# A change to a kernel

A Trainium2 kernel in raw Bass. Each change is traced through the code before it is run; then its result is given, and at the end why.

## The inputs

The reference program's inputs, by name, type and shape:

~~~text
x: float32 [256, 512]
src: int32 [4096]
dst: int32 [4096]
edge_weight: float32 [4096]
L0_gnn_W: float32 [512, 512]
L0_gnn_b: float32 [512]
L0_gnn_diffusion_weights: float32 [4]
L0_ffn_gw1: float32 [512, 256]
L0_ffn_gb1: float32 [256]
L0_ffn_gw2: float32 [256, 8]
L0_ffn_gb2: float32 [8]
L0_ffn_we1: float32 [8, 512, 1024]
L0_ffn_be1: float32 [8, 1024]
L0_ffn_we2: float32 [8, 1024, 512]
L0_ffn_be2: float32 [8, 512]
L1_gnn_weight: float32 [512, 512]
L1_gnn_bias: float32 [512]
L1_ffn_Wr: float32 [8, 512]
L1_ffn_W1: float32 [8, 64, 512]
L1_ffn_W2: float32 [8, 512, 64]
L2_gnn_alpha: float32 [1]
L2_gnn_beta: float32 [1]
L2_gnn_sigma: float32 [1]
L2_ffn_Wg: float32 [512, 16]
L2_ffn_bg: float32 [16]
L2_ffn_We: float32 [16, 512, 512]
L2_ffn_be: float32 [16, 512]
L3_gnn_W: float32 [512, 1024]
L3_gnn_b: float32 [512]
L3_ffn_Wr: float32 [512, 8]
L3_ffn_br: float32 [8]
L3_ffn_W1: float32 [8, 512, 64]
L3_ffn_b1: float32 [8, 64]
L3_ffn_W2: float32 [8, 64, 512]
L3_ffn_b2: float32 [8, 512]
~~~

## The kernel

This version passes the check below. Parts that the changes do not touch are left out, as marked.

~~~python
from contextlib import ExitStack
import concourse.bass as bass
from concourse import mybir
ALU = mybir.AluOpType
ACT = mybir.ActivationFunctionType
F32 = mybir.dt.float32
F32R = mybir.dt.float32r
BF16 = mybir.dt.bfloat16
I32 = mybir.dt.int32
U32 = mybir.dt.uint32
AX_X = mybir.AxisListType.X
P = 128
N = 256
NT = N // P
D = 512
DC = D // P
EDGES = 4096
EC = EDGES // P
EU = 4
HU = 8
EXPERTS = 8
H0 = 1024
HC = H0 // P
LN_EPS = 1e-5
NORM_FLOOR = 1e-12
DIFFUSION_STEPS = 3
SMOOTH_STEPS = 10
GATES2 = 16
def build(nc, x, src, dst, edge_weight, L0_gnn_W, L0_gnn_b, L0_gnn_diffusion_weights, L0_ffn_gw1, L0_ffn_gb1,
# ... lines 30 to 33 left out
    with ExitStack() as ctx:
        def sb(name, shape, dt=F32):
            return ctx.enter_context(nc.sbuf_tensor(name, shape, dt))
        sems = {}
        def sig(name):
            if name not in sems:
                sems[name] = ctx.enter_context(nc.semaphore(name))
            return sems[name]
# ... lines 42 to 44 left out
        GIVEN = {
# ... lines 46 to 55 left out
        def at(stage, name, n):
            given = GIVEN[name]
            return sig(name), n + sum(k for s, k in given.items() if every.index(s) < every.index(stage))
        X = sb("X", [P, NT, D])
# ... lines 60 to 65 left out
        other = halves[:, 1]
        cur = sb("cur", [P, NT, D])
        acc = sb("acc", [P, NT, D])
# ... lines 69 to 89 left out
        spread = sb("spread", [EXPERTS, D])
        edge_i = sb("edge_i", [P, 2, EC], I32)
        edge_f = sb("edge_f", [P, 2, EC])
        ew = sb("ew", [P, EC])
        ew_hi = sb("ew_hi", [P, EC], F32R)
        ew_lo = sb("ew_lo", [P, EC])
        hot_sr = sb("hot_sr", [P, EU, N], F32R)
        hot_dw = sb("hot_dw", [P, EU, 2 * N], F32R)
        cnt = sb("cnt", [P, NT, N])
        adj = sb("adj", [P, NT, N])
        adj_sum = sb("adj_sum", [P, NT])
        adj_inv = sb("adj_inv", [P, NT])
        adj_last = sb("adj_last", [P, NT])
        wgt = sb("wgt", [P, NT, N])
        wgtT = sb("wgtT", [P, NT, N])
        mean_w = sb("mean_w", [P, NT, N])
        deg_inv = sb("deg_inv", [P, N])
        diff_w = sb("diff_w", [P, DIFFUSION_STEPS + 1])
        bias_rows = sb("bias_rows", [70, P])
        bias_cols = sb("bias_cols", [P, 70])
        gb2_b = sb("gb2_b", [P, EXPERTS])
        br_b = sb("br_b", [P, EXPERTS])
        bg_b = sb("bg_b", [P, GATES2])
        be2_sb = sb("be2_sb", [EXPERTS, D])
        b2_sb = sb("b2_sb", [EXPERTS, D])
        b0_b = sb("b0_b", [P, D])
# ... lines 116 to 138 left out
        cw = sb("cw", [P, NT, EXPERTS])
        cwT = sb("cwT", [EXPERTS, N])
        chosen = sb("chosen", [P, NT, EXPERTS], BF16)
        slot = sb("slot", [P, NT, EXPERTS])
        before = sb("before", [P, 4, 4 + EXPERTS])
        plan = sb("plan", [P, 2, EXPERTS], I32)
        off_diag = sb("off_diag", [P, NT, N])
        norm_diag = sb("norm_diag", [P, NT, P])
        cross = supT[:, 0:2, :]
        sim = supT[:, 2:4, :]
        sup = sb("sup", [P, NT, N])
        loopT = sb("loopT", [P, NT, N])
        loop = sb("loop", [P, NT, N])
        loopTs = sb("loopTs", [P, NT, N])
        twoT = sb("twoT", [P, NT, N])
        sc = sb("sc", [P, 16])
        norm = sb("norm", [P, NT])
        r2 = sb("r2", [P, NT])
        rb = sb("rb", [P, NT])
        meanT = sb("meanT", [P, DC])
        pick = sb("pick", [P, 8], U32)
        w0 = sb("w0", [P, DC, D])
# ... lines 161 to 170 left out
        hot_s, hot_d = hots[:, 0], hots[:, 1]
# ... lines 172 to 176 left out
        PS = ctx.enter_context(nc.psum_tensor("PS", [P, 8, 512], F32))
        TR, OUT, SMALL, HID0, HID = 0, 2, 4, 4, 6
        YB, GB = 6, 7
        block = ctx.enter_context(nc.Block())
        @block.sync
        def _(sp):
            def load(to, of, name):
                sp.dma_start(to, of).then_inc(sig(name), 16)
            def load_expert(e, u):
                load(we1_ring[u], L0_ffn_we1[bass.ds(e, 1)].rearrange("a (c p) n -> p (a c) n", p=P), f"ld_we1_slot{u}")
                load(we2_ring[u], L0_ffn_we2[bass.ds(e, 1)].rearrange("a (k p) n -> p (a k) n", p=P), f"ld_we2_slot{u}")
            load(X[:], x.rearrange("(t p) d -> p t d", p=P), "ld_x")
            load(edge_i[:, 0, :], src.rearrange("(p j) -> p j", p=P), "ld_edges")
            load(edge_i[:, 1, :], dst.rearrange("(p j) -> p j", p=P), "ld_edges")
            load(w0[:], L0_gnn_W.rearrange("(c p) n -> p c n", p=P), "ld_w0")
            load(b0_b[:], L0_gnn_b.partition_broadcast(P), "ld_b0")
            load(diff_w[:], L0_gnn_diffusion_weights.partition_broadcast(P), "ld_b0")
            load(bias_rows[0:64, :], L0_ffn_be1.rearrange("e (k p) -> (e k) p", p=P), "ld_bias_rows")
            load(bias_rows[64:66, :], L0_ffn_gb1.rearrange("(k p) -> k p", p=P), "ld_bias_rows")
            load(bias_rows[66:70, :], L3_ffn_b1.rearrange("(a e) f -> a (e f)", a=4), "ld_bias_rows")
            load(gw1[:], L0_ffn_gw1.rearrange("(c p) n -> p c n", p=P), "ld_gate0")
            load(gw2[:], L0_ffn_gw2.rearrange("(c p) n -> p c n", p=P), "ld_gate0")
            load(gb2_b[:], L0_ffn_gb2.partition_broadcast(P), "ld_gate0")
            load(be2_sb[:], L0_ffn_be2, "ld_be2")
            load(ew[:], edge_weight.rearrange("(p j) -> p j", p=P), "ld_ew")
            load_expert(0, 0)
# ... lines 203 to 216 left out
            for c in range(DC):
                load(w2_raw[:, c, :].rearrange("p (e f) -> p e f", e=EXPERTS),
                     L1_ffn_W2[:, c * P:(c + 1) * P, :].rearrange("e p f -> p e f"), "ld_w2_raw")
            sp.wait_ge(sig("counted"), 1)
            load_expert(1, 1)
            with sp.Fori(1, EXPERTS // 2) as g:
# ... lines 223 to 246 left out
        def _(pool):
            g = nc.gpsimd
            g.iota(iota[:], [[1, N]], base=0, channel_multiplier=0,
                   allow_small_or_imprecise_dtypes=True).then_inc(sig("const_iota"), 1)
            g.memset(ident[:], 0.0).then_inc(sig("pool_fill"), 1)
            g.memset(ones[:], 1.0).then_inc(sig("pool_fill"), 1)
# ... lines 253 to 256 left out
            def inverse_std(s):
                for t in range(NT):
                    pool.wait_ge(*at(s, "var", t + 1))
                    g.tensor_scalar(rstd[:, t:t + 1], mv[:, t, 1:2], LN_EPS, None, ALU.add).then_inc(sig("var_eps"), 1)
                    pool.wait_ge(sig("var_eps"), NT * every.index(s) + t + 1)
                    g.tensor_tensor(rstd[:, t:t + 1], rstd[:, t:t + 1], neg_half[:, t:t + 1],
                                    ALU.pow).then_inc(sig("rstd"), 1)
            inverse_std("G0")
            g.iota(iota8[:], [[1, EXPERTS]], base=0, channel_multiplier=0,
                   allow_small_or_imprecise_dtypes=True).then_inc(sig("const_iota"), 1)
            g.memset(ones_b[:], 1.0).then_inc(sig("const_upto"), 1)
            g.memset(before[:], 0.0).then_inc(sig("const_upto"), 1)
            pool.wait_ge(sig("const_upto"), 1)
            g.affine_select(out=upto[:], in_=ones_b[:], compare_op=ALU.is_ge, fill=0.0, base=0,
# ... lines 271 to 280 left out
            for t in range(NT):
                g.affine_select(out=off_diag[:, t, :], in_=off_diag[:, t, :], compare_op=ALU.not_equal, fill=0.0,
                                base=t * P, pattern=[[-1, N]], channel_multiplier=1).then_inc(sig("const_mask"), 1)
            for s in ("F0", "G1", "F1", "G2"):
                inverse_std(s)
            pool.wait_ge(sig("G2_sumsq"), NT)
# ... lines 287 to 292 left out
        def _(dve):
            v = nc.vector
            own = [0]
            def done(ins):
                own[0] += 1
                ins.then_inc(sig("dve_own"), 1)
                dve.wait_ge(sig("dve_own"), own[0])
            def norm_tile(s, t):
                done(v.bn_stats(bn[:, t, :], X[:, t, :]))
                v.bn_aggr(mv[:, t, :], bn[:, t, :]).then_inc(sig("var"), 1)
                dve.wait_ge(*at(s, "rstd", t + 1))
                v.tensor_scalar(xn[:, t, :], X[:, t, :], mv[:, t, 0:1], rstd[:, t:t + 1],
                                ALU.subtract, ALU.mult).then_inc(sig("xn"), 1)
            def top2(s, t, bias, softmax_of_two):
                dve.wait_ge(*at(s, "logits", t + 1))
                of = PS[:, SMALL + t, 0:EXPERTS]
                if bias is None:
                    done(v.tensor_copy(lg[:, t, 0:EXPERTS], of))
                else:
                    done(v.tensor_tensor(lg[:, t, 0:EXPERTS], of, bias[:], ALU.add))
                done(v.max(mx[:, t, :], lg[:, t, 0:EXPERTS]))
                v.tensor_scalar(neg_m[:, t:t + 1], mx[:, t, 0:1], -1.0, None, ALU.mult).then_inc(sig("neg_m"), 1)
                dve.wait_ge(*at(s, "exp", t + 1))
                done(v.reciprocal(rs[:, t:t + 1], sm[:, t:t + 1]))
                done(v.tensor_scalar(sw[:, t, :], ex[:, t, 0:EXPERTS], rs[:, t:t + 1], None, ALU.mult))
                done(v.max(m2[:, t, :], sw[:, t, :]))
                if softmax_of_two:
                    v.tensor_tensor(gap[:, t:t + 1], m2[:, t, 1:2], m2[:, t, 0:1],
                                    ALU.subtract).then_inc(sig("F0_gap"), 1)
                done(v.max_index(ix[:, t, :], m2[:, t, :], sw[:, t, :]))
                done(v.tensor_copy(ixf[:, t, :], ix[:, t, 0:2]))
                if softmax_of_two:
                    done(v.tensor_scalar(chosen[:, t, :], iota8[:], ixf[:, t, 0:1], None, ALU.is_equal))
                    v.scalar_tensor_tensor(chosen[:, t, :], in0=iota8[:], scalar=ixf[:, t, 1:2], in1=chosen[:, t, :],
                                           op0=ALU.is_equal, op1=ALU.add).then_inc(sig("F0_chosen"), 1)
                    dve.wait_ge(sig("F0_gap_exp"), t + 1)
                    done(v.tensor_scalar(pw[:, t, 0:1], gap[:, t:t + 1], 1.0, None, ALU.add))
                    done(v.reciprocal(pw[:, t, 0:1], pw[:, t, 0:1]))
                    done(v.tensor_tensor(pw[:, t, 1:2], pw[:, t, 0:1], gap[:, t:t + 1], ALU.mult))
                    weight = pw
                else:
                    weight = m2
                v.tensor_scalar(cwa[:, t, :], iota8[:], ixf[:, t, 0:1], weight[:, t, 0:1], ALU.is_equal, ALU.mult)
                done(v.tensor_scalar(cwb[:, t, :], iota8[:], ixf[:, t, 1:2], weight[:, t, 1:2],
                                     ALU.is_equal, ALU.mult))
                v.tensor_tensor(cw[:, t, :], cwa[:, t, :], cwb[:, t, :], ALU.add).then_inc(sig("cw"), 1)
            def take_cwT(s, t):
                dve.wait_ge(*at(s, "cwT_ps", t + 1))
                v.tensor_copy(cwT[:, t * P:(t + 1) * P], PS[0:EXPERTS, SMALL + t, 0:P]).then_inc(sig("cwT"), 1)
            def take_support(s):
                dve.wait_ge(*at(s, "supT_ps", 1))
                v.tensor_copy(supT[:, 0:2, :], PS[:, TR, :]).then_inc(sig("supT0"), 1)
            dve.wait_ge(sig("ld_x"), 16)
            for t in range(NT):
                norm_tile("G0", t)
            dve.wait_ge(sig("ld_edges"), 32)
            dve.wait_ge(sig("const_iota"), 1)
            done(v.tensor_copy(edge_f[:], edge_i[:]))
            ends8 = edge_f[:].rearrange("p s (g u) -> p s g u", u=HU)
            hot_s8 = hot_s.rearrange("p (g u) n -> p g u n", u=HU)
            hot_d8 = hot_d.rearrange("p (g u) n -> p g u n", u=HU)
            with dve.Fori(0, EC // HU) as i:
                for u in range(HU):
                    v.tensor_scalar(hot_s8[:, bass.ds(i, 1), u], iota[:], ends8[:, 0, bass.ds(i, 1), u], None,
                                    ALU.is_equal)
                    v.tensor_scalar(hot_d8[:, bass.ds(i, 1), u], iota[:], ends8[:, 1, bass.ds(i, 1), u], None,
                                    ALU.is_equal).then_inc(sig("hot"), 1)
            dve.wait_ge(sig("ld_b0"), 32)
            for t in range(NT):
                dve.wait_ge(sig("G0_h"), t + 1)
                v.tensor_tensor(cur[:, t, :], PS[:, OUT + t, :], b0_b[:], ALU.add).then_inc(sig("G0_cur"), 1)
            dve.wait_ge(sig("counted"), 1)
            for t in range(NT):
                v.tensor_copy(cnt[:, t, :], PS[:, 4 + t, 0:N]).then_inc(sig("cnt"), 1)
            dve.wait_ge(sig("cntT"), 1)
            for t in range(NT):
                ins = v.tensor_tensor(adj[:, t, :], cnt[:, t, :], PS[:, 6 + t, 0:N], ALU.add)
            done(ins)
            for t in range(NT):
                ins = v.tensor_scalar(adj[:, t, :], adj[:, t, :], 1.0, 0.0, ALU.min, ALU.add,
                                      accum_out=adj_sum[:, t:t + 1])
            done(ins)
            for t in range(NT):
                v.tensor_tensor(adj[:, t, t * P:(t + 1) * P], adj[:, t, t * P:(t + 1) * P], ident[:],
                                ALU.add).then_inc(sig("adj"), 1)
            done(v.tensor_scalar(adj_inv[:], adj_sum[:], 1.0, 1.0, ALU.add, ALU.max))
            done(v.reciprocal(adj_inv[:], adj_inv[:]))
            v.tensor_scalar(adj_last[:], adj_inv[:], diff_w[:, DIFFUSION_STEPS:DIFFUSION_STEPS + 1], None, ALU.mult)
            for t in range(NT):
                ins = v.tensor_scalar(acc[:, t, :], cur[:, t, :], diff_w[:, 0:1], None, ALU.mult)
            done(ins)
            for k in range(1, DIFFUSION_STEPS):
                z = (cur, other)[k % 2]
                for t in range(NT):
                    dve.wait_ge(sig("G0_step"), NT * (k - 1) + t + 1)
                    v.tensor_scalar(z[:, t, :], PS[:, (TR, OUT)[k % 2] + t, :], adj_inv[:, t:t + 1], None,
                                    ALU.mult).then_inc(sig("G0_cur"), 1)
                dve.wait_ge(sig("G0_cur"), NT * (k + 1))
                for t in range(NT):
                    ins = v.scalar_tensor_tensor(acc[:, t, :], in0=z[:, t, :], scalar=diff_w[:, k:k + 1],
                                                 in1=acc[:, t, :], op0=ALU.mult, op1=ALU.add)
                done(ins)
            for t in range(NT):
                dve.wait_ge(sig("G0_step"), NT * (DIFFUSION_STEPS - 1) + t + 1)
                done(v.scalar_tensor_tensor(acc[:, t, :], in0=PS[:, (TR, OUT)[DIFFUSION_STEPS % 2] + t, :],
                                            scalar=adj_last[:, t:t + 1], in1=acc[:, t, :], op0=ALU.mult, op1=ALU.add))
                done(v.scalar_tensor_tensor(X[:, t, :], in0=acc[:, t, :], scalar=0.0, in1=X[:, t, :],
                                            op0=ALU.max, op1=ALU.add))
                norm_tile("F0", t)
            dve.wait_ge(sig("bias_ps"), 1)
            v.tensor_copy(bias_cols[:], PS[:, 7, 256:326]).then_inc(sig("bias_cols"), 1)
            dve.wait_ge(sig("ld_gate0"), 48)
            dve.wait_ge(sig("const_iota"), 2)
            for t in range(NT):
                top2("F0", t, gb2_b, True)
            dve.wait_ge(sig("F0_place"), 1)
            place = PS[:, GB, 0:NT * EXPERTS].rearrange("p (t e) -> p t e", t=NT)
            done(v.tensor_tensor(slot[:], place, chosen[:], ALU.mult))
            done(v.tensor_scalar(slot[:], slot[:], -1.0, None, ALU.add))
            def pick_tokens(e):
                for t in range(NT):
                    ins = v.tensor_scalar(pickT[:, t, :], iota[:, 0:P], slot[:, t, bass.ds(e, 1)], None, ALU.is_equal)
                ins.then_inc(sig("F0_pickT"), 1)
            pick_tokens(0)
            done(v.tensor_scalar(before[:, 0, 4:4 + EXPERTS], PS[:, GB, 2 * EXPERTS:3 * EXPERTS], float(P), None,
                                 ALU.is_gt))
            v.tensor_copy(plan[:, 0, :], before[:, 0, 4:4 + EXPERTS])
            done(v.tensor_tensor(before[:, 1, 4:4 + EXPERTS], before[:, 0, 3:3 + EXPERTS],
                                 before[:, 0, 2:2 + EXPERTS], ALU.add))
            for k in range(1, 3):
                done(v.tensor_tensor(before[:, k + 1, 4:4 + EXPERTS], before[:, k, 4:4 + EXPERTS],
                                     before[:, k, 4 - 2 ** k:4 - 2 ** k + EXPERTS], ALU.add))
            v.tensor_copy(plan[:, 1, :], before[:, 3, 4:4 + EXPERTS]).then_inc(sig("F0_plan"), 1)
            dve.wait_ge(sig("ld_ew"), 16)
            done(v.tensor_copy(ew_hi[:], ew[:]))
# ... lines 428 to 431 left out
            def weighted(g):
                for u in range(EU):
                    v.tensor_scalar(hot_sr[:, u, :], iota[:], ends[:, 0, bass.ds(g, 1), u], None, ALU.is_equal)
                    v.tensor_scalar(hot_dw[:, u, 0:N], iota[:], ends[:, 1, bass.ds(g, 1), u],
                                    hi[:, bass.ds(g, 1), u], ALU.is_equal, ALU.mult)
                    v.tensor_scalar(hot_dw[:, u, N:2 * N], iota[:], ends[:, 1, bass.ds(g, 1), u],
                                    lo[:, bass.ds(g, 1), u], ALU.is_equal, ALU.mult).then_inc(sig("hotw"), 1)
            for t in range(NT):
                take_cwT("F0", t)
            for t in range(NT):
                dve.wait_ge(*at("F0", "out", t + 1))
                ins = v.tensor_tensor(X[:, t, :], PS[:, OUT + t, :], X[:, t, :], ALU.add)
            ins.then_inc(sig("F0_added"), 1)
            weighted(0)
            dve.wait_ge(sig("F0_plan"), 1)
            def add_block(e):
                for t in range(NT):
                    ins = v.scalar_tensor_tensor(X[:, t, :], in0=PS[:, OUT + t, :], scalar=cw[:, t, bass.ds(e, 1)],
                                                 in1=X[:, t, :], op0=ALU.mult, op1=ALU.add)
                return ins
            def add_expert(e):
                dve.wait_ge(sig("F0_scattered"), e + 1)
                dve.wait_ge(sig("F0_added"), e + 1)
                add_block(e).then_inc(sig("F0_added"), 1)
            def expert(e, first=False, last=False):
                second = dve.value_load(plan[0:1, 0, bass.ds(e, 1)], min_val=0, max_val=1)
                s = dve.value_load(plan[0:1, 1, bass.ds(e, 1)], min_val=0, max_val=EXPERTS)
                if not last:
                    dve.wait_ge(sig("F0_gath_ps"), e * 2 + 2)
                    pick_tokens(e + 1)
                if not first:
                    add_expert(e - 1)
                dve.wait_ge(sig("F0_y"), e + 1)
                dve.wait_ge(sig("F0_y_hi"), e + 1)
                v.tensor_tensor(y_lo[:], PS[:, YB, :], y_hi[:].bitcast(F32), ALU.subtract).then_inc(sig("F0_y_lo"), 1)
                with dve.If(second > 0):
                    for t in range(NT):
                        ins = v.tensor_scalar(pickT2[:, t, :], iota[:, P:2 * P], slot[:, t, bass.ds(e, 1)], None,
                                              ALU.is_equal)
                    ins.then_inc(sig("second_dve"), 1)
                    dve.wait_ge(sig("second_pe"), s * 5 + 5)
                    dve.wait_ge(sig("F0_added"), e + 1)
                    add_block(e).then_inc(sig("second_dve"), 1)
                    dve.wait_ge(sig("second_dve"), s * 2 + 2)
                    v.memset(touched, 0.0)
                if not last:
                    dve.wait_ge(sig("hotw_used"), e * EU + EU)
                    weighted(e + 1)
# ... lines 480 to 482 left out
            expert(EXPERTS - 1, last=True)
            dve.wait_ge(sig("hotw_used"), EC)
            for t in range(NT):
                ins = v.tensor_copy(wgt[:, t, :], PS[:, TR + t, 0:N])
            done(ins)
            for t in range(NT):
                v.tensor_tensor(wgt[:, t, :], PS[:, TR + t, N:2 * N], wgt[:, t, :], ALU.add).then_inc(sig("wgt"), 1)
            add_expert(EXPERTS - 1)
            dve.wait_ge(sig("F0_added"), EXPERTS + 1)
            for t in range(NT):
                norm_tile("G1", t)
# ... lines 494 to 511 left out
            def small_experts(s, bias):
                top2(s, 0, bias, False)
                take_cwT(s, 0)
                top2(s, 1, bias, False)
                for t in range(NT):
                    if t:
                        take_cwT(s, t)
                    dve.wait_ge(*at(s, "spread", t + 1))
                    dve.wait_ge(*at(s, "act", t + 1))
                    hidden = wide[:, t * DC:(t + 1) * DC, 0:P]
                    v.tensor_tensor(hidden, hidden, PS[:, TR + t, :].rearrange("p (k n) -> p k n", k=DC),
                                    ALU.mult).then_inc(sig("hid"), 1)
# ... lines 524 to 562 left out
            for t in range(NT):
                v.tensor_scalar(acc[:, t, :], xn[:, t, :], rb[:, t:t + 1], None, ALU.mult).then_inc(sig("G2_const"), 1)
            dve.wait_ge(sig("G2_loopT"), NT)
            for t in range(NT):
# ... lines 567 to 569 left out
            for t in range(NT):
                dve.wait_ge(sig("G2_const_ps"), t + 1)
                v.scalar_tensor_tensor(spare[:, t, :], in0=PS[:, OUT + t, :], scalar=r2[:, t:t + 1],
                                       in1=acc[:, t, :], op0=ALU.mult, op1=ALU.add).then_inc(sig("G2_const2"), 1)
            for t in range(NT):
                dve.wait_ge(sig("G2_twoT_ps"), t + 1)
                v.tensor_copy(twoT[:, t, :], PS[:, 4 + t, 0:N]).then_inc(sig("G2_twoT"), 1)
            dve.wait_ge(sig("G2_const2"), NT)
            for t in range(NT):
# ... lines 579 to 624 left out
            for t in range(NT):
                dve.wait_ge(*at("F3", "out", t + 1))
                v.tensor_tensor(X[:, t, :], PS[:, OUT + t, :], X[:, t, :], ALU.add).then_inc(sig("X_final"), 1)
        @block.scalar
        def _(act):
            a = nc.scalar
            def take_transposed(s, t):
                act.wait_ge(*at(s, "xT", t + 1))
                of = PS[:, TR:TR + 2, :].rearrange("p b (c n) -> p (b c) n", c=2)[:, :, t * P:(t + 1) * P]
                a.activation(xnT[:, :, t * P:(t + 1) * P], of, ACT.Copy).then_inc(sig("xnT"), 1)
            def router_exp(s, t, softmax_of_two=False):
                act.wait_ge(*at(s, "neg_m", t + 1))
                a.activation(ex[:, t, 0:EXPERTS], lg[:, t, 0:EXPERTS], ACT.Exp, bias=neg_m[:, t:t + 1],
                             accum_out=sm[:, t:t + 1]).then_inc(sig("exp"), 1)
                if softmax_of_two:
                    act.wait_ge(sig("F0_gap"), t + 1)
                    a.activation(gap[:, t:t + 1], gap[:, t:t + 1], ACT.Exp).then_inc(sig("F0_gap_exp"), 1)
            def take_support(s):
                act.wait_ge(*at(s, "supT_ps", 2))
                a.activation(supT[:, 2:4, :], PS[:, TR + 1, :], ACT.Copy).then_inc(sig("supT1"), 1)
            def activate(s, t, func, bias):
                act.wait_ge(*at(s, "hidden", t + 1))
                if bias:
                    for k in range(DC):
                        ins = a.activation(wide[:, t * DC + k, 0:P], PS[:, HID + t, k * P:(k + 1) * P], func,
                                           bias=bias_cols[:, 66 + k:67 + k])
                else:
                    ins = a.activation(wide[:, t * DC:(t + 1) * DC, 0:P],
                                       PS[:, HID + t, :].rearrange("p (k n) -> p k n", k=DC), func)
                ins.then_inc(sig("act"), 1)
# ... lines 655 to 672 left out
            def take_gathered(e, u):
                act.wait_ge(sig("F0_gath_ps"), e * 2 + 1)
                a.activation(put[:, u, :], PS[:, YB, 0:N], ACT.Copy).then_inc(sig("F0_gath"), 1)
                act.wait_ge(sig("F0_gath_ps"), e * 2 + 2)
                a.activation(gathT, gb, ACT.Copy).then_inc(sig("F0_gath"), 1)
            def expert(g, u, last=False):
                e = g * 2 + u
                second = act.value_load(plans[0:1, 0, bass.ds(g, 1), u], min_val=0, max_val=1)
                s = act.value_load(plans[0:1, 1, bass.ds(g, 1), u], min_val=0, max_val=EXPERTS)
                def gelu(k, bias, name):
                    a.activation(hid0[:, k, :], PS[:, HID0 + k // 4, (k % 4) * P:(k % 4 + 1) * P], ACT.Gelu,
                                 bias=bias).then_inc(sig(name), 1)
# ... lines 685 to 692 left out
                with act.If(second > 0):
                    a.activation(be1_now[:], be1_cols[:, bass.ds(g, 1), u, :], ACT.Copy).then_inc(sig("second_act"), 1)
                    act.wait_ge(sig("second_pe"), s * 5 + 1)
                    a.activation(put2, PS[:, HID0, 0:N], ACT.Copy)
# ... lines 697 to 729 left out
            def take_w3T(k):
                act.wait_ge(sig("w3T_ps"), k + 1)
                a.activation(w3T[:, k, :], PS[:, 4 + k % 4, :], ACT.Copy).then_inc(sig("w3T"), 1)
# ... lines 733 to 751 left out
        def _(pe):
            mm = nc.tensor.matmul
            turn = nc.tensor.transpose
            def transposes(s, t):
                pe.wait_ge(*at(s, "xn", t + 1))
                if t:
                    pe.wait_ge(*at(s, "xnT", t))
                for c in range(DC):
                    ins = turn(PS[:, TR + c // 2, (c % 2) * N + t * P:(c % 2) * N + (t + 1) * P],
                               xn[:, t, c * P:(c + 1) * P], ident[:])
                ins.then_inc(sig("xT"), 1)
            def xnT_ready(s, t):
                pe.wait_ge(*at(s, "xnT", t + 1))
            def project(t, lhsT, w, name="out", more=False, first=True):
                for c in range(DC):
                    ins = mm(PS[:, OUT + t, :], lhsT(c, t), w[:, c, :], start=first and c == 0,
                             stop=not more and c == DC - 1)
                if not more:
                    ins.then_inc(sig(name), 1)
            def of_xnT(c, t):
                return xnT[:, c, t * P:(t + 1) * P]
            def of_supT(c, t):
                return supT[:, c, t * P:(t + 1) * P]
            def of_wide(c, t):
                return wide[:, t * DC + c, 0:P]
            def logits(t, lhsT, w, chunks):
                for c in range(chunks):
                    ins = mm(PS[:, SMALL + t, 0:EXPERTS], lhsT(c, t), w[:, c, :], start=c == 0, stop=c == chunks - 1)
                ins.then_inc(sig("logits"), 1)
            def transpose_cw(s, t):
                pe.wait_ge(*at(s, "cw", t + 1))
                turn(PS[0:EXPERTS, SMALL + t, 0:P], cw[:, t, :], ident[:]).then_inc(sig("cwT_ps"), 1)
            def aggregate(m):
                for c in range(DC):
                    for t in range(NT):
                        ins = mm(PS[:, TR + c // 2, (c % 2) * N:(c % 2 + 1) * N], xn[:, t, c * P:(c + 1) * P], m[:, t, :],
                                 start=t == 0, stop=t == NT - 1)
                    if c % 2 == 1:
                        ins.then_inc(sig("supT_ps"), 1)
            def graph_step(lhsT, z, bank, name, ready):
                for t in range(NT):
                    for k in range(NT):
                        if t == 0:
                            ready(k)
                        ins = mm(PS[:, bank + t, :], lhsT[:, k, t * P:(t + 1) * P], z[:, k, :],
                                 start=k == 0, stop=k == NT - 1)
                    ins.then_inc(sig(name), 1)
            pe.wait_ge(sig("const_ident"), 1)
            for t in range(NT):
                transposes("G0", t)
                xnT_ready("G0", t)
                pe.wait_ge(sig("ld_w0"), 16)
                project(t, of_xnT, w0, "G0_h")
            hot_s8 = hot_s.rearrange("p (g u) n -> p g u n", u=HU)
            hot_d8 = hot_d.rearrange("p (g u) n -> p g u n", u=HU)
            def count_edges(g, n, u, first, last):
                pe.wait_ge(sig("hot"), n)
                for t in range(NT):
                    ins = mm(PS[:, 4 + t, 0:N], hot_s8[:, g, u, t * P:(t + 1) * P],
                             hot_d8[:, g, u, :], start=first, stop=last)
                return ins
            for u in range(HU):
                count_edges(0, u + 1, u, u == 0, False)
            with pe.Fori(1, EC // HU - 1) as i:
                for u in range(HU):
                    pe.wait_ge(sig("hot"), i * HU + (u + 1))
                    for t in range(NT):
                        mm(PS[:, 4 + t, 0:N],
                           hot_s8[:, bass.ds(i, 1), u, t * P:(t + 1) * P].rearrange("p a n -> p (a n)"),
                           hot_d8[:, bass.ds(i, 1), u].rearrange("p a n -> p (a n)"), start=False, stop=False)
            for u in range(HU):
                ins = count_edges(EC // HU - 1, EC - HU + u + 1, u, False, u == HU - 1)
            ins.then_inc(sig("counted"), 1)
            pe.wait_ge(sig("cnt"), NT)
            for t in range(NT):
                for k in range(NT):
                    ins = turn(PS[:, 6 + t, k * P:(k + 1) * P], cnt[:, k, t * P:(t + 1) * P], ident[:])
            ins.then_inc(sig("cntT"), 1)
            pe.wait_ge(sig("adj"), NT)
            for k in range(DIFFUSION_STEPS):
                graph_step(adj, (cur, other)[k % 2], (OUT, TR)[k % 2], "G0_step",
                           lambda j: pe.wait_ge(sig("G0_cur"), NT * k + j + 1))
            pe.wait_ge(sig("ld_w1_raw"), 16)
            for c in range(DC):
                if c >= 2:
                    pe.wait_ge(sig("w1T"), c - 1)
                for k in range(DC):
                    ins = turn(PS[:, 6 + c % 2, k * P:(k + 1) * P], w1_raw[:, k, c * P:(c + 1) * P], ident[:])
# ... lines 840 to 844 left out
            for t in range(NT):
                transposes("F0", t)
                xnT_ready("F0", t)
                for j in range(NT):
                    for c in range(DC):
# ... lines 850 to 852 left out
                pe.wait_ge(sig("F0_gate_act"), NT * (t + 1))
                logits(t, lambda c, t: wide[:, c, t * P:(t + 1) * P], gw2, NT)
            pe.wait_ge(sig("const_upto"), 3)
            pe.wait_ge(sig("F0_chosen"), 1)
            mm(PS[:, GB, 0:EXPERTS], upto[:], chosen[:, 0, :], start=True, stop=True)
            pe.wait_ge(sig("F0_chosen"), 2)
            for k in range(2):
                cols = PS[:, GB, (k + 1) * EXPERTS:(k + 2) * EXPERTS]
                mm(cols, ones_b[:], chosen[:, 0, :], start=True, stop=False)
                ins = mm(cols, (upto, ones_b)[k][:], chosen[:, 1, :], start=False, stop=True)
            ins.then_inc(sig("F0_place"), 1)
            for t in range(NT):
                transpose_cw("F0", t)
            pe.wait_ge(sig("ld_be2"), 16)
            for t in range(NT):
                pe.wait_ge(*at("F0", "cwT", t + 1))
                mm(PS[:, OUT + t, :], cwT[:, t * P:(t + 1) * P], be2_sb[:], start=True, stop=True).then_inc(sig("out"), 1)
            plans = plan[:].rearrange("p a (g u) -> p a g u", u=2)
            def gather(picks):
                for c in range(DC):
                    for t in range(NT):
                        ins = mm(PS[:, GB, c * P:(c + 1) * P], xn[:, t, c * P:(c + 1) * P], picks[:, t, :],
                                 start=t == 0, stop=t == NT - 1)
                return ins
            def turn_picks(bank, picks):
                for t in range(NT):
                    ins = turn(PS[:, bank, t * P:(t + 1) * P], picks[:, t, :], ident[:])
                return ins
            def gather_expert(e):
                pe.wait_ge(sig("F0_pickT"), e + 1)
                turn_picks(YB, pickT).then_inc(sig("F0_gath_ps"), 1)
                gather(pickT).then_inc(sig("F0_gath_ps"), 1)
            def hidden_units(u, tokens, name):
                for k in range(HC):
                    for c in range(DC):
                        ins = mm(PS[:, HID0 + k // 4, (k % 4) * P:(k % 4 + 1) * P],
                                 we1_ring[u][:, c, k * P:(k + 1) * P], tokens[:, c, :], start=c == 0, stop=c == DC - 1)
                    if k % 4 == 3:
                        ins.then_inc(sig(name), 1)
            def scatter(e, u):
                pe.wait_ge(sig("F0_y_hi"), e + 1)
                pe.wait_ge(sig("F0_y_lo"), e + 1)
                pe.wait_ge(sig("F0_added"), e + 1)
                for t in range(NT):
                    for part, of in enumerate((y_hi, y_lo)):
                        ins = mm(PS[:, OUT + t, :], put[:, u, t * P:(t + 1) * P], of[:], start=part == 0, stop=part == 1)
                ins.then_inc(sig("F0_scattered"), 1)
            def expert(g, u, first=False, last=False):
                e = g * 2 + u
                second = pe.value_load(plans[0:1, 0, bass.ds(g, 1), u], min_val=0, max_val=1)
                s = pe.value_load(plans[0:1, 1, bass.ds(g, 1), u], min_val=0, max_val=EXPERTS)
                pe.wait_ge(sig(f"ld_we1_slot{u}"), g * 16 + 16)
                pe.wait_ge(sig("F0_gath"), e * 2 + 2)
                hidden_units(u, gathT, "F0_hidden")
                if not first:
                    pe.wait_ge(sig("hotw"), e * EU + 1)
                    scatter(e - 1, (u + 1) % 2)
                if not last:
                    gather_expert(e + 1)
                    pe.wait_ge(sig("F0_gath"), e * 2 + 3)
                pe.wait_ge(sig(f"ld_we2_slot{u}"), g * 16 + 16)
                for k in range(HC):
                    pe.wait_ge(sig("F0_act"), e * HC + (k + 1))
                    ins = mm(PS[:, YB, :], hid0[:, k, :], we2_ring[u][:, k, :], start=k == 0, stop=k == HC - 1)
                ins.then_inc(sig("F0_y"), 1)
                with pe.If(second > 0):
                    pe.wait_ge(sig("second_dve"), s * 2 + 1)
                    if not last:
                        pe.wait_ge(sig("F0_gath"), e * 2 + 4)
                    turn_picks(HID0, pickT2)
# ... lines 923 to 931 left out
                    pe.wait_ge(sig("second_act"), s * (HC + 3) + (HC + 3))
                    pe.wait_ge(sig("F0_added"), e + 1)
                    for t in range(NT):
                        ins = mm(PS[:, OUT + t, :], put2[:, t * P:(t + 1) * P], y2, start=True, stop=True)
# ... lines 936 to 980 left out
            def small_experts(s, wr, w1, w2, b2):
                def hidden(t):
                    for k in range(DC):
                        for c in range(DC):
                            ins = mm(PS[:, HID + t, k * P:(k + 1) * P], w1[:, c, k * P:(k + 1) * P], of_xnT(c, t),
                                     start=c == 0, stop=c == DC - 1)
                    ins.then_inc(sig("hidden"), 1)
                def spread_weights(t):
                    pe.wait_ge(*at(s, "cwT", t + 1))
                    for k in range(DC):
                        ins = mm(PS[:, TR + t, k * P:(k + 1) * P], spread[:, k * P:(k + 1) * P],
                                 cwT[:, t * P:(t + 1) * P], start=True, stop=True)
                    ins.then_inc(sig("spread"), 1)
# ... lines 994 to 1024 left out
            def transpose_w3(k):
                for c in range(DC):
                    ins = turn(PS[:, 4 + k % 4, c * P:(c + 1) * P], w3_raw[:, c, k * P:(k + 1) * P], ident[:])
                ins.then_inc(sig("w3T_ps"), 1)
# ... lines 1029 to 1032 left out
            pe.wait_ge(sig("G2_loopT"), NT)
            graph_step(loopT, acc, OUT, "G2_const_ps", lambda k: pe.wait_ge(sig("G2_const"), k + 1))
            pe.wait_ge(sig("G2_loop"), NT)
            pe.wait_ge(sig("G2_loopTs"), NT)
# ... lines 1037 to 1043 left out
            for k in range(SMOOTH_STEPS // 2):
                graph_step(twoT, (other, cur)[k % 2] if k else xn, (OUT, TR)[k % 2], "G2_two",
                           lambda j: pe.wait_ge(sig("G2_cur"), NT * (k - 1) + j + 1) if k else None)
            transposes("F2", 0)
            pe.wait_ge(*at("F2", "xn", NT))
# ... lines 1049 to 1088 left out
_INS = ['x', 'src', 'dst', 'edge_weight', 'L0_gnn_W', 'L0_gnn_b', 'L0_gnn_diffusion_weights', 'L0_ffn_gw1',
# ... lines 1090 to 1093 left out
def kernel(**inputs):
# ... lines 1095 to 1100 left out
    for name in _INS:
        a = _np.ascontiguousarray(inputs[name])
        arrays[f"in_{name}_dram"] = a
        args.append(nc.dram_tensor(f"in_{name}_dram", a.shape, _mybir.dt.from_np(a.dtype), kind="ExternalInput").ap())
    args.append(nc.dram_tensor("out_dram", (N, D), F32, kind="ExternalOutput").ap())
# ... lines 1106 to 1109 left out
~~~

## The check

Each version is built for the chip and then run in the instruction-level simulator with its race detector on. The run must end, and the outputs must be finite and agree with the reference within bounds. A version can fail by a data race, a semaphore race, a deadlock, NaN or inf, wrong values, a read of memory that it has not written, or a refusal by the build. The simulator fills memory that was never written with NaN and refuses most reads of bytes that still belong to an earlier tile.

## Change 1, to the kernel above

~~~diff
--- before.py
+++ after.py
@@ -99,7 +99,6 @@
         adj = sb("adj", [P, NT, N])
         adj_sum = sb("adj_sum", [P, NT])
         adj_inv = sb("adj_inv", [P, NT])
-        adj_last = sb("adj_last", [P, NT])
         wgt = sb("wgt", [P, NT, N])
         wgtT = sb("wgtT", [P, NT, N])
         mean_w = sb("mean_w", [P, NT, N])
@@ -151,6 +150,7 @@
         loop = sb("loop", [P, NT, N])
         loopTs = sb("loopTs", [P, NT, N])
         twoT = sb("twoT", [P, NT, N])
+        scaled, scaled2, poly = loop, loopT, twoT
         sc = sb("sc", [P, 16])
         norm = sb("norm", [P, NT])
         r2 = sb("r2", [P, NT])
@@ -185,9 +185,9 @@
             def load_expert(e, u):
                 load(we1_ring[u], L0_ffn_we1[bass.ds(e, 1)].rearrange("a (c p) n -> p (a c) n", p=P), f"ld_we1_slot{u}")
                 load(we2_ring[u], L0_ffn_we2[bass.ds(e, 1)].rearrange("a (k p) n -> p (a k) n", p=P), f"ld_we2_slot{u}")
-            load(X[:], x.rearrange("(t p) d -> p t d", p=P), "ld_x")
             load(edge_i[:, 0, :], src.rearrange("(p j) -> p j", p=P), "ld_edges")
             load(edge_i[:, 1, :], dst.rearrange("(p j) -> p j", p=P), "ld_edges")
+            load(X[:], x.rearrange("(t p) d -> p t d", p=P), "ld_x")
             load(w0[:], L0_gnn_W.rearrange("(c p) n -> p c n", p=P), "ld_w0")
             load(b0_b[:], L0_gnn_b.partition_broadcast(P), "ld_b0")
             load(diff_w[:], L0_gnn_diffusion_weights.partition_broadcast(P), "ld_b0")
@@ -297,12 +297,16 @@
                 own[0] += 1
                 ins.then_inc(sig("dve_own"), 1)
                 dve.wait_ge(sig("dve_own"), own[0])
-            def norm_tile(s, t):
+            def row_stats(t):
                 done(v.bn_stats(bn[:, t, :], X[:, t, :]))
                 v.bn_aggr(mv[:, t, :], bn[:, t, :]).then_inc(sig("var"), 1)
+            def normalise(s, t):
                 dve.wait_ge(*at(s, "rstd", t + 1))
                 v.tensor_scalar(xn[:, t, :], X[:, t, :], mv[:, t, 0:1], rstd[:, t:t + 1],
                                 ALU.subtract, ALU.mult).then_inc(sig("xn"), 1)
+            def norm_tile(s, t):
+                row_stats(t)
+                normalise(s, t)
             def top2(s, t, bias, softmax_of_two):
                 dve.wait_ge(*at(s, "logits", t + 1))
                 of = PS[:, SMALL + t, 0:EXPERTS]
@@ -342,21 +346,26 @@
             def take_support(s):
                 dve.wait_ge(*at(s, "supT_ps", 1))
                 v.tensor_copy(supT[:, 0:2, :], PS[:, TR, :]).then_inc(sig("supT0"), 1)
-            dve.wait_ge(sig("ld_x"), 16)
-            for t in range(NT):
-                norm_tile("G0", t)
             dve.wait_ge(sig("ld_edges"), 32)
             dve.wait_ge(sig("const_iota"), 1)
             done(v.tensor_copy(edge_f[:], edge_i[:]))
             ends8 = edge_f[:].rearrange("p s (g u) -> p s g u", u=HU)
             hot_s8 = hot_s.rearrange("p (g u) n -> p g u n", u=HU)
             hot_d8 = hot_d.rearrange("p (g u) n -> p g u n", u=HU)
-            with dve.Fori(0, EC // HU) as i:
+            def one_hots(i):
                 for u in range(HU):
                     v.tensor_scalar(hot_s8[:, bass.ds(i, 1), u], iota[:], ends8[:, 0, bass.ds(i, 1), u], None,
                                     ALU.is_equal)
                     v.tensor_scalar(hot_d8[:, bass.ds(i, 1), u], iota[:], ends8[:, 1, bass.ds(i, 1), u], None,
                                     ALU.is_equal).then_inc(sig("hot"), 1)
+            one_hots(0)
+            dve.wait_ge(sig("ld_x"), 16)
+            for t in range(NT):
+                row_stats(t)
+            for t in range(NT):
+                normalise("G0", t)
+            with dve.Fori(1, EC // HU) as i:
+                one_hots(i)
             dve.wait_ge(sig("ld_b0"), 32)
             for t in range(NT):
                 dve.wait_ge(sig("G0_h"), t + 1)
@@ -377,25 +386,30 @@
                                 ALU.add).then_inc(sig("adj"), 1)
             done(v.tensor_scalar(adj_inv[:], adj_sum[:], 1.0, 1.0, ALU.add, ALU.max))
             done(v.reciprocal(adj_inv[:], adj_inv[:]))
-            v.tensor_scalar(adj_last[:], adj_inv[:], diff_w[:, DIFFUSION_STEPS:DIFFUSION_STEPS + 1], None, ALU.mult)
-            for t in range(NT):
-                ins = v.tensor_scalar(acc[:, t, :], cur[:, t, :], diff_w[:, 0:1], None, ALU.mult)
+            for t in range(NT):
+                v.tensor_scalar(scaled[:, t, :], adj[:, t, :], adj_inv[:, t:t + 1], None, ALU.mult).then_inc(sig("G0_scaled"), 1)
+            for t in range(NT):
+                v.tensor_scalar(acc[:, t, :], cur[:, t, :], diff_w[:, 0:1], None, ALU.mult)
+                ins = v.tensor_scalar(poly[:, t, :], adj[:, t, :], diff_w[:, 1:2], None, ALU.mult)
             done(ins)
-            for k in range(1, DIFFUSION_STEPS):
-                z = (cur, other)[k % 2]
-                for t in range(NT):
-                    dve.wait_ge(sig("G0_step"), NT * (k - 1) + t + 1)
-                    v.tensor_scalar(z[:, t, :], PS[:, (TR, OUT)[k % 2] + t, :], adj_inv[:, t:t + 1], None,
-                                    ALU.mult).then_inc(sig("G0_cur"), 1)
-                dve.wait_ge(sig("G0_cur"), NT * (k + 1))
-                for t in range(NT):
-                    ins = v.scalar_tensor_tensor(acc[:, t, :], in0=z[:, t, :], scalar=diff_w[:, k:k + 1],
-                                                 in1=acc[:, t, :], op0=ALU.mult, op1=ALU.add)
-                done(ins)
-            for t in range(NT):
-                dve.wait_ge(sig("G0_step"), NT * (DIFFUSION_STEPS - 1) + t + 1)
-                done(v.scalar_tensor_tensor(acc[:, t, :], in0=PS[:, (TR, OUT)[DIFFUSION_STEPS % 2] + t, :],
-                                            scalar=adj_last[:, t:t + 1], in1=acc[:, t, :], op0=ALU.mult, op1=ALU.add))
+            for k in range(2, DIFFUSION_STEPS + 1):
+                for t in range(NT):
+                    dve.wait_ge(sig("G0_power"), NT * (k - 2) + t + 1)
+                    power = PS[:, (TR, HID)[k % 2] + t, 0:N]
+                    if k < DIFFUSION_STEPS:
+                        v.tensor_scalar((scaled, scaled2)[(k - 1) % 2][:, t, :], power, adj_inv[:, t:t + 1], None,
+                                        ALU.mult).then_inc(sig("G0_scaled"), 1)
+                for t in range(NT):
+                    ins = v.scalar_tensor_tensor(poly[:, t, :], in0=PS[:, (TR, HID)[k % 2] + t, 0:N],
+                                                 scalar=diff_w[:, k:k + 1], in1=poly[:, t, :], op0=ALU.mult, op1=ALU.add)
+                    if k == DIFFUSION_STEPS:
+                        ins.then_inc(sig("G0_poly"), 1)
+                if k < DIFFUSION_STEPS:
+                    done(ins)
+            for t in range(NT):
+                dve.wait_ge(sig("G0_step"), t + 1)
+                done(v.scalar_tensor_tensor(acc[:, t, :], in0=PS[:, TR + t, :], scalar=adj_inv[:, t:t + 1],
+                                            in1=acc[:, t, :], op0=ALU.mult, op1=ALU.add))
                 done(v.scalar_tensor_tensor(X[:, t, :], in0=acc[:, t, :], scalar=0.0, in1=X[:, t, :],
                                             op0=ALU.max, op1=ALU.add))
                 norm_tile("F0", t)
@@ -438,10 +452,6 @@
                                     lo[:, bass.ds(g, 1), u], ALU.is_equal, ALU.mult).then_inc(sig("hotw"), 1)
             for t in range(NT):
                 take_cwT("F0", t)
-            for t in range(NT):
-                dve.wait_ge(*at("F0", "out", t + 1))
-                ins = v.tensor_tensor(X[:, t, :], PS[:, OUT + t, :], X[:, t, :], ALU.add)
-            ins.then_inc(sig("F0_added"), 1)
             weighted(0)
             dve.wait_ge(sig("F0_plan"), 1)
             def add_block(e):
@@ -461,6 +471,11 @@
                     pick_tokens(e + 1)
                 if not first:
                     add_expert(e - 1)
+                else:
+                    for t in range(NT):
+                        dve.wait_ge(*at("F0", "out", t + 1))
+                        ins = v.tensor_tensor(X[:, t, :], PS[:, OUT + t, :], X[:, t, :], ALU.add)
+                    ins.then_inc(sig("F0_added"), 1)
                 dve.wait_ge(sig("F0_y"), e + 1)
                 dve.wait_ge(sig("F0_y_hi"), e + 1)
                 v.tensor_tensor(y_lo[:], PS[:, YB, :], y_hi[:].bitcast(F32), ALU.subtract).then_inc(sig("F0_y_lo"), 1)
@@ -797,40 +812,47 @@
                                  start=k == 0, stop=k == NT - 1)
                     ins.then_inc(sig(name), 1)
             pe.wait_ge(sig("const_ident"), 1)
-            for t in range(NT):
-                transposes("G0", t)
+            hot_s8 = hot_s.rearrange("p (g u) n -> p g u n", u=HU)
+            hot_d8 = hot_d.rearrange("p (g u) n -> p g u n", u=HU)
+            def count_edges(g, first=False, last=False):
+                for u in range(HU):
+                    pe.wait_ge(sig("hot"), g * HU + (u + 1))
+                    for t in range(NT):
+                        ins = mm(PS[:, 4 + t, 0:N],
+                                 hot_s8[:, bass.ds(g, 1), u, t * P:(t + 1) * P].rearrange("p a n -> p (a n)"),
+                                 hot_d8[:, bass.ds(g, 1), u].rearrange("p a n -> p (a n)"),
+                                 start=first and u == 0, stop=last and u == HU - 1)
+                return ins
+            def project_h(t):
                 xnT_ready("G0", t)
                 pe.wait_ge(sig("ld_w0"), 16)
                 project(t, of_xnT, w0, "G0_h")
-            hot_s8 = hot_s.rearrange("p (g u) n -> p g u n", u=HU)
-            hot_d8 = hot_d.rearrange("p (g u) n -> p g u n", u=HU)
-            def count_edges(g, n, u, first, last):
-                pe.wait_ge(sig("hot"), n)
-                for t in range(NT):
-                    ins = mm(PS[:, 4 + t, 0:N], hot_s8[:, g, u, t * P:(t + 1) * P],
-                             hot_d8[:, g, u, :], start=first, stop=last)
-                return ins
-            for u in range(HU):
-                count_edges(0, u + 1, u, u == 0, False)
+            count_edges(0, first=True)
+            for t in range(NT):
+                transposes("G0", t)
+            project_h(0)
             with pe.Fori(1, EC // HU - 1) as i:
-                for u in range(HU):
-                    pe.wait_ge(sig("hot"), i * HU + (u + 1))
-                    for t in range(NT):
-                        mm(PS[:, 4 + t, 0:N],
-                           hot_s8[:, bass.ds(i, 1), u, t * P:(t + 1) * P].rearrange("p a n -> p (a n)"),
-                           hot_d8[:, bass.ds(i, 1), u].rearrange("p a n -> p (a n)"), start=False, stop=False)
-            for u in range(HU):
-                ins = count_edges(EC // HU - 1, EC - HU + u + 1, u, False, u == HU - 1)
-            ins.then_inc(sig("counted"), 1)
+                count_edges(i)
+            project_h(1)
+            count_edges(EC // HU - 1, last=True).then_inc(sig("counted"), 1)
             pe.wait_ge(sig("cnt"), NT)
             for t in range(NT):
                 for k in range(NT):
                     ins = turn(PS[:, 6 + t, k * P:(k + 1) * P], cnt[:, k, t * P:(t + 1) * P], ident[:])
             ins.then_inc(sig("cntT"), 1)
             pe.wait_ge(sig("adj"), NT)
-            for k in range(DIFFUSION_STEPS):
-                graph_step(adj, (cur, other)[k % 2], (OUT, TR)[k % 2], "G0_step",
-                           lambda j: pe.wait_ge(sig("G0_cur"), NT * k + j + 1))
+            for k in range(2, DIFFUSION_STEPS + 1):
+                of = (scaled, scaled2)[k % 2]
+                for t in range(NT):
+                    for j in range(NT):
+                        if t == 0:
+                            pe.wait_ge(sig("G0_scaled"), NT * (k - 2) + j + 1)
+                        ins = mm(PS[:, (TR, HID)[k % 2] + t, 0:N], adj[:, j, t * P:(t + 1) * P], of[:, j, :],
+                                 start=j == 0, stop=j == NT - 1)
+                    ins.then_inc(sig("G0_power"), 1)
+            pe.wait_ge(sig("G0_cur"), NT)
+            pe.wait_ge(sig("G0_poly"), NT)
+            graph_step(poly, cur, TR, "G0_step", lambda j: None)
             pe.wait_ge(sig("ld_w1_raw"), 16)
             for c in range(DC):
                 if c >= 2:
@@ -863,10 +885,6 @@
             ins.then_inc(sig("F0_place"), 1)
             for t in range(NT):
                 transpose_cw("F0", t)
-            pe.wait_ge(sig("ld_be2"), 16)
-            for t in range(NT):
-                pe.wait_ge(*at("F0", "cwT", t + 1))
-                mm(PS[:, OUT + t, :], cwT[:, t * P:(t + 1) * P], be2_sb[:], start=True, stop=True).then_inc(sig("out"), 1)
             plans = plan[:].rearrange("p a (g u) -> p a g u", u=2)
             def gather(picks):
                 for c in range(DC):
@@ -907,6 +925,12 @@
                 if not first:
                     pe.wait_ge(sig("hotw"), e * EU + 1)
                     scatter(e - 1, (u + 1) % 2)
+                else:
+                    pe.wait_ge(sig("ld_be2"), 16)
+                    for t in range(NT):
+                        pe.wait_ge(*at("F0", "cwT", t + 1))
+                        mm(PS[:, OUT + t, :], cwT[:, t * P:(t + 1) * P], be2_sb[:], start=True,
+                           stop=True).then_inc(sig("out"), 1)
                 if not last:
                     gather_expert(e + 1)
                     pe.wait_ge(sig("F0_gath"), e * 2 + 3)
~~~

### Trace

1. The hunks in order.
   - `adj_last` is dropped. `scaled, scaled2, poly` become names for `loop, loopT, twoT`, each [P, 2, 256] F32.
   - The edge loads move ahead of `ld_x`.
   - `norm_tile` is split into `row_stats` and `normalise`.
   - DVE makes one-hot group 0, then the G0 norm, then groups 1 to 3.
   - DVE diffusion becomes a matrix polynomial. It touches `G0_scaled`, `G0_power`, `G0_poly`, `G0_step`, and banks 0/1 and 6/7.
   - The F0 bias add of X moves into `expert(first=True)`.
   - PE counts group 0 first, then does G0 transposes and `project_h`.
   - PE builds the powers in TR and HID, and the final step in TR.
   - The `be2_sb` matmuls move from before the experts to after `hidden_units` of the first expert.

2. Loads and one-hots. `ld_edges` is waited at 32, the full count of its two DMAs, and `ld_x` at 16, so the load order is free. `one_hots(0)` sends `hot` to 8, and the Fori trips 1, 2, 3 bring 16, 24, 32. PE waits 1..8, then its Fori 1..2 waits 9..24, then 25..32. `start` is true only at g=0, u=0 and `stop` only at g=3, u=7. Counts agree.

3. Does the early `count_edges(0)` form a cycle? PE needs `hot` 8, which DVE gives after `const_iota` and the edges. DVE then needs `rstd` from the pool, which needs only `var`. Nothing there waits on PE, so there is no cycle.

4. G0 norm. Both `row_stats` run first. `normalise("G0", 0)` waits `rstd` 1, which follows `var` 1 and so the first `bn_aggr`; t=1 waits 2. `transposes("G0", 1)` waits `xnT` 1, so ACT has left TR for the first half. `project_h(0)` and `project_h(1)` wait `xnT` 1 and 2 and write banks 2 and 3, while the open counting groups sit in banks 4 and 5. Different banks keep the written-bits apart.

5. The algebra. The old terms are w1·DA·h, w2·DADA·h, w3·DADADA·h, with D the diagonal `adj_inv` and A the matrix `adj`. The new `poly` is w1·A + w2·ADA + w3·ADADA, multiplied by `cur` and scaled by `adj_inv`. At k=2, `of` is `scaled`, the bank is TR, and DVE writes `scaled2`. At k=3, `of` is `scaled2` and the bank is HID. A is symmetric, being `cnt` plus its transpose, clamped, plus identity. Hence `poly` is symmetric and legal as `lhsT` without a turn. Values agree.

6. Semaphores of the polynomial. `G0_scaled` reaches 2 from `scaled` and 4 from `scaled2`; PE waits 1, 2 and then 3, 4. `G0_power` reaches 4; DVE waits 1, 2, 3, 4. `G0_poly` reaches 2 and PE waits 2. The k=2 accumulation ends in `done(ins)` before k=3 reads `poly`. Banks 6/7 held the turned counts, whose DVE reads precede `adj`, and PE waits `adj` 2. The w1 transposes into 6/7 come after `G0_poly` 2, so the k=3 reads are over.

7. Who reads the last diffusion banks, and who writes them next? DVE runs, per t, `dve.wait_ge(sig("G0_step"), t + 1)`, then reads `PS[:, TR + t, :]`, then `norm_tile("F0", t)`. So trip t=0 reads bank 0, ends by raising `xn` to 3 (two from G0), and only then does trip t=1 read bank 1. PE, after the w1 transposes, calls `transposes("F0", 0)`. Its wait is `at("F0", "xn", 1)`, that is 3 if G0 is given 2. For t=0 there is no `xnT` wait. It writes `PS[:, TR + c // 2, ...]`, and c=2 and c=3 go to bank 1, columns 0..127 and 256..383.

8. Is there an edge from the t=1 read of bank 1 to that write? The read is issued after the `xn` increment that releases PE. The t=1 semaphores, `dve_own`, `var` 4 and `xn` 4, are all later, and PE waits none of them before that write in printed code. PE's other waits here are `ld_w1_raw` and `w1T`; no printed DVE line raises `w1T`. Before the change the last step landed in `(OUT, TR)[2 % 2]` = OUT, banks 2/3, so these transposes touched nothing DVE still read. Lines 840 to 844 are left out; nothing printed in them closes this. The write and read of bank 1 are unordered. PSUM on the skill's account does not arbitrate: a TensorE write and a VectorE read on one bank and quadrant at once is a collision, and the reader can get wrong data.

9. The moved `be2_sb` matmuls. Before, PE waited `cwT` for both t before any expert work. Now the wait stands after `hidden_units(u, gathT, "F0_hidden")`. `transpose_cw` puts its output in `PS[0:EXPERTS, SMALL + t, 0:P]`, banks 4 and 5, and DVE reads these in `take_cwT("F0", t)`. `hidden_units` writes `HID0 + k // 4`, also banks 4 and 5, from k=0 at columns 0..127.

10. What holds `hidden_units(0)` back? Its waits are `ld_we1_slot0` 16 and `F0_gath` 2. The latter follows ACT's copies, `F0_gath_ps` 2, and `F0_pickT` 1. DVE raises `F0_pickT` in `pick_tokens(0)`, ahead of the plan arithmetic, the `ld_ew` wait and `take_cwT`. A wait on `F0_plan` would also precede `take_cwT`. So no printed edge orders the cwT reads before the writes of the same columns. Overlap gives a race, and a late DVE would copy hidden units as weights. The call site of the first expert is partly left out.

11. Does the moved X add deadlock? In expert 0, DVE issues `pick_tokens(1)` after `F0_gath_ps` 2 and then waits `out`. PE issues the `out` matmuls after `cwT`, then `gather_expert(1)` waits `F0_pickT` 2, already issued. `add_expert(0)` still waits `F0_added` 1, and `scatter(0, 0)` does too, so OUT is read before it is rewritten. No cycle.

12. Weighing. Two missing orders stand: bank 1 between DVE's second final-step read and PE's first F0 transposes, and banks 4/5 between `take_cwT` and `hidden_units`. The first is met earlier, and it exists in program order on every schedule, since `xn` 3 is raised before the read is issued. Counts and values otherwise hold. The forecast is a data race report on PSUM bank TR+1.

Verdict before the run: it fails with a data race (chance of passing: 4 in 100).

### Result

The version failed with a data race.

~~~text
PsumBankConflict: PSUM bank conflict (core 0): PE WRITE(PS) and the earlier DVE READ(PS) both use PSUM bank 1, partitions 0-31, and nothing orders them: the earlier instruction is DVE instruction #101 and engine PE is only synchronized with DVE instructions through #100.
Prior Instruction I-556 : DVE TensorScalarPtr wait:S[G0_step]>=2 out=[dt.float32@acc_set+512:[[1024, 128], [1, 512]]] in=[dt.float32@PS_set+512:[[4096, 128], [1, 512]], dt.float32@adj_inv_set+1:[[2, 128], [1, 1]], dt.float32@acc_set+512:[[1024, 128], [1, 512]]] op0=AluOpType.mult reverse0=False op1=AluOpType.add reverse1=False apply_transpose=False is_tensor_scalar_addr=False is_scalar_tensor_tensor=True is_tensor_tensor_scan=False negate_second_output=False  update:S[dve_own]++1
Current Instruction I-2137 :  PE Matmult out=[dt.float32@PS_set+512:[[4096, 128], [1, 128]]] in=[dt.float32@ident_set:[[128, 128], [1, 128]], dt.float32@xn_set+256:[[1024, 128], [1, 128]]] start_tensor_calc=True stop_tensor_calc=True is_transpose=True tile_size=(128, 128) tile_position=(0, 0) 
~~~

## Trying a fix

Step 8 found it: DVE #101 reads bank 1 at `G0_step` 2; PE's F0 transpose writes it, synchronized only through #100. Banks 2/3 are free after `G0_cur`. Step 10's lost `cwT` order also needs restoring; it likewise guarded the bank GB count read after `pick_tokens(0)`.

~~~diff
--- before.py
+++ after.py
@@ -409,5 +409,5 @@
             for t in range(NT):
                 dve.wait_ge(sig("G0_step"), t + 1)
-                done(v.scalar_tensor_tensor(acc[:, t, :], in0=PS[:, TR + t, :], scalar=adj_inv[:, t:t + 1],
+                done(v.scalar_tensor_tensor(acc[:, t, :], in0=PS[:, OUT + t, :], scalar=adj_inv[:, t:t + 1],
                                             in1=acc[:, t, :], op0=ALU.mult, op1=ALU.add))
                 done(v.scalar_tensor_tensor(X[:, t, :], in0=acc[:, t, :], scalar=0.0, in1=X[:, t, :],
@@ -853,5 +853,5 @@
             pe.wait_ge(sig("G0_cur"), NT)
             pe.wait_ge(sig("G0_poly"), NT)
-            graph_step(poly, cur, TR, "G0_step", lambda j: None)
+            graph_step(poly, cur, OUT, "G0_step", lambda j: None)
             pe.wait_ge(sig("ld_w1_raw"), 16)
             for c in range(DC):
@@ -886,4 +886,5 @@
             for t in range(NT):
                 transpose_cw("F0", t)
+            pe.wait_ge(*at("F0", "cwT", NT))
             plans = plan[:].rearrange("p a (g u) -> p a g u", u=2)
             def gather(picks):
~~~

The final step now fills banks 2/3, so the F0 transposes meet no pending DVE read there, and `G0_cur` 2 proves the projections were read. The `cwT` wait precedes every expert write to banks 4, 5 and 7; DVE reaches those copies without expert work, so it adds no cycle. The moved bias matmuls stay moved. The remaining risk is a left-out line that counts `G0_step` to 6 or shares `loop`, `loopT` or `twoT`. Chance of passing: 83 in 100.

The patched version passed the check.

The run confirms that the patched order passes; it was not run on a chip. Banks 2/3 cure the bank 1 fault. The `cwT` wait also gives up overlap of DVE's copies with the first gather; their overlap with the first `hidden_units` was itself the second race. It could stand under `first`, just before `hidden_units`, if left-out lines order the GB count read. The printed lines bear out "likewise guarded": `gather_expert` can be called only below its definition, which stood below the old `cwT` waits. Whether a left-out wait also orders that read is not shown. No run tested the `cwT` wait alone.

## Why change 1 failed

The deciding rule is a missing order between a TensorE write and a VectorE read of one bank and quadrant. The Trainium skill's PSUM page says the hardware does not arbitrate, raises a collision error and can give the reader wrong data. Before the change, `(OUT, TR)[k % 2]` at k=2 kept the last step in OUT. A chip is exposed too whenever the two overlap (not run).

The trace in hindsight. Steps 7 and 8 decided it, and the message's pair confirms them. Step 7's count leans on the left-out `GIVEN` table ("if G0 is given 2"), and step 8 rests on left-out PE lines; the message settles the missing order. Steps 9 and 10 named a second race, `take_cwT` against `hidden_units` in banks 4 and 5. The first run stopped earlier, so no run showed it. The printed lines support it, and the patched version does not have it, because PE waits `at("F0", "cwT", NT)` right after the F0 `transpose_cw` calls. Step 12's count of two missing orders left one out: DVE reads the counts in bank GB after `pick_tokens(0)` has raised `F0_pickT`, and that semaphore is the only wait in `gather_expert` ahead of the first `gather`, which writes GB. Only a left-out wait, such as one on `F0_plan`, could order these two in change 1.

To carry over. When a change moves a result to other PSUM banks, find the next access to those banks by another engine and check that it is ordered after every earlier access there. Here that means the last half's read, not only the half whose processing raises the semaphore.
